# Two layers, each causal token mixing followed by a routed expert MLP

A Trainium2 kernel in raw Bass, and a series of changes to it. Each change is traced through the code, then its result is given.

The kernel is one block with five engine programs that order each other by semaphores, most of them in `Z`. In layer 0 the PE computes scores twice: p1 units fill the three banks of `ring_m`, from which the DVE takes causal row maxima, and exp units fill the three banks of `ring_e`, whose contraction also carries the negated maxima in rows 96 to 98 of `QK`. Exponentials land in two slots of `Pr`, and PV matmuls accumulate them with `V`, whose ones column gives the row sums. `m_ready`/`m_free` and `e_ready`/`e_free` guard the two rings, while the routing steps run between the attention units. Token rows are then scattered to expert slots by indirect DMA from GpSimd, multiplied by the expert weights and scattered back, and layer 1 does the same with its own mixing and experts.

## The kernel

This version passes the check below. Parts that the changes do not touch are left out, as marked.

~~~python
from contextlib import ExitStack
import numpy as np
import concourse.bass as bass
from concourse import mybir
ALU = mybir.AluOpType
ACT = mybir.ActivationFunctionType
F32 = mybir.dt.float32
BF16 = mybir.dt.bfloat16
I32 = mybir.dt.int32
AX_X = mybir.AxisListType.X
P = 128
B, S, D = 2, 1024, 128
T = B * S
NT = T // P
H, DK = 16, 8
HG = 4
NG = B * (H // HG)
QT = S // P
E = 8
I0 = 512
NB0 = 2 * T // P + E
XB0, YB0 = 8, 4
# ... lines 23 to 26 left out
HT = 6
HS = [(115 * min(k, 4) + 114 * max(k - 4, 0), 115 if k < 4 else 114) for k in range(HT)]
ROW = D + 2
BIG = 3.0e38
EPS = 1e-5
W_META, ID_META = D, D + 1
SCALE = float(DK) ** -0.5
C_ID, C_UP, C_LT, C_SEL, C_K128, C_BLK, C_SLOT, C_DUMP = 0, 128, 256, 384, 392, 408, 448, 576
C_W = 608
TWO_PI = 2.0 * float(np.pi)
# ... lines 37 to 39 left out
ROUND = 12582912.0
PI_DOWN = 3.1415925
HALF_PI = float(np.float32(np.pi / 2))
def exp_units(kt):
    return HG * (2 * min(kt, QT // 2) + max(kt - QT // 2, 0))
EXP_UNITS = exp_units(QT)
def max_tiles(k, kt):
    if kt < QT // 2:
        return k + 1, ([[7, 0], [6, 1], [5, 2], [4, 3]] if k < 1 else [[7], [4], [5], [2]])[kt]
    return k + 2, ([] if k < 0 else [[0], [6], [3], [1]][kt - QT // 2])
# ... lines 50 to 76 left out
def build(nc, x, WQ, WK, WV, WO, gate, w1, w2, w3, WomT, b_om, log_scale, gamma, beta, W1T, b1, W2T, b2,
# ... lines 78 to 80 left out
    qscr = nc.dram_tensor("q_parts", (3, P, T), BF16, kind="Internal").ap()
    kscr = nc.dram_tensor("k_parts", (H, 4, DK, T), BF16, kind="Internal").ap()
    xs = [nc.dram_tensor("slots0", (NB0 * P, ROW), F32, kind="Internal").ap(),
          nc.dram_tensor("slots1", (SLOTS1 + 2 * T, ROW), F32, kind="Internal").ap()]
    ys = [nc.dram_tensor("results0", (2 * T + NB0 * P, D), F32, kind="Internal").ap(),
          nc.dram_tensor("results1", (2 * T + SLOTS1, D), F32, kind="Internal").ap()]
    with ExitStack() as ctx:
        def sb(name, shape, dt=F32):
            return ctx.enter_context(nc.sbuf_tensor(name, shape, dt))
        def sem(name):
            return ctx.enter_context(nc.semaphore(name))
        C = sb("C", [P, C_W])
        ident = C[:, C_ID:C_ID + P]
        bc = sb("bc", [P, 4, P], BF16)
        ident_b, upper_b, before_b, ones_b = (bc[:, i, :] for i in range(4))
        ones_d = sb("ones_d", [P, P])
        ones_f = sb("ones_f", [P, P])
        idt = sb("idt", [P, 2 * NT], I32)
        rows = [sb("rows_a", [P, NT, ROW]), sb("rows_b", [P, NT, ROW])]
        xn = rows[0][:, :, 0:D]
        shared = sb("shared", [P, T])
        xnT = shared[:, :]
        attn = shared[:, :].rearrange("p (n d) -> p n d", d=D)
        stat = sb("stat", [P, NT, 6])
        mv = sb("mv", [P, NT, 2])
        rstd = sb("rstd", [P, 4, NT])
        rt = sb("rt", [P, 11, NT, E])
        rs = sb("rs", [P, 8, NT])
        sel_b = sb("sel_b", [P, 2, NT, E], BF16)
        cmp = sb("cmp", [P, NB0 * E])
        posn = sb("posn", [P, 2, NT], I32)
        blk_f = sb("blk_f", [P, 4, NB0])
        blk_e = sb("blk_e", [P, NB0], I32)
        gate_sb = sb("gate_sb", [P, 2, 32])
        AW, MW = 101 * 256, 66 * 256
        arena = sb("arena", [P, AW + MW])
        def region(at, words, dt=F32):
            a = arena[:, at:at + words]
            return a if dt is F32 else a.bitcast(dt)
        QK = region(0, 12288, BF16).rearrange("p (s j o t) -> p s j o t", s=3, j=HG, o=2)
        Pr = region(12288, 8192).rearrange("p (s j t) -> p s j t", s=2, j=HG)
        parts_q = region(12288, 3072, BF16).rearrange("p (g t) -> p g t", g=3)
        parts_k = region(12288 + 3072, 4096, BF16).rearrange("p (g t) -> p g t", g=4)
        rem = region(12288 + 7168, 1024).rearrange("p (s t) -> p s t", s=2)
        V = region(20480, NT * H * 9).rearrange("p (n h d) -> p n h d", n=NT, h=H)
        OT = region(22784, 1024)
        mrow = region(23808, 1024, BF16).rearrange("p (s t) -> p s t", s=2)
        MP = region(24832, 1024, BF16).rearrange("p (s m c) -> p s m c", s=2, m=32)
        x_in = region(AW + 12288, 2048).rearrange("p (n d) -> p n d", d=D)
        wqkv = region(AW + 14336, 512).rearrange("p (w d) -> p w d", w=4)
        masked = region(AW + 14848, 768, BF16).rearrange("p (s c) -> p s c", s=3)
        tail_mask = region(AW + 15616, 512)
        mpart = sb("mpart", [P, 32, 2])
        msm = sb("msm", [P, 4, 32])
        rc = sb("rc", [P, 4, HG])
        wo_sb = region(AW + 16160, P)
        A2 = AW
        w1_sb = region(A2, 4096)
        w3_sb = region(A2 + 4096, 4096)
        w2_sb = region(A2 + 8192, 4096)
        o = A2 + 12288
        xb0 = region(o, XB0 * ROW).rearrange("p (s c) -> p s c", s=XB0); o += XB0 * ROW
        yb0 = region(o, YB0 * ROW).rearrange("p (s c) -> p s c", s=YB0); o += YB0 * ROW
        xT0 = region(o, 256).rearrange("p (s c) -> p s c", s=2); o += 256
        sg0 = region(o, 1024).rearrange("p (s c) -> p s c", s=2); o += 1024
# ... lines 146 to 176 left out
        banks = ctx.enter_context(nc.psum_tensor("banks", [P, 8, 512], F32))
# ... lines 178 to 180 left out
        ring_e = [banks[:, i, :] for i in range(3)]
        ring_m = [banks[:, 3 + i, :] for i in range(3)]
        names = """sum_ps sum_sb ld_const ld_x ld_proj ld_moe0 ld_posr ld_L1 pads_in xn_ready xT_ps xT_sb proj_ps
            p1_done rem_done v_ps v_sb ld_gate lg_ps lg_sb selb_ready pre_ps pre_sb routed
            m_ready m_free e_ready e_free pv_done o_evac turned mp_ready mrow_ready mrow_in
            aT_ps aT_sb s_ps s_done rows_ready scattered blkpos_ready a_ps a_sb g_ps u_ps
            sg_done hid_done ht_ps ht_done y_ps y_done f_done gated ew_free om_ps om_done
            phi_ready abs_ready trig_done ctx_ready sq_done st_ps wprep cb_ps rb_diag rb_ps
            rb_sb h1_ps h1_pre h1_act h2_ps s1_done out_done dve_chain gates_exp gates_d v_ones
            r_done p2_done k_zero mem_set zero_o x2_done wg_ps wg_done el_done sqrt_in sqrt_out
            y1_done a1_ps a1_sb u1_ps g1_ps hid1_done act1_done gate_zero lt_ps lt_sb"""
        Z = {n: sem(n) for n in names.split()}
        qk_store = [sem(f"qk_store{i}") for i in range(B)]
        slot_in = [sem(f"slot_in{i}") for i in range(3)]
        xb_in = [sem(f"xb_in{i}") for i in range(XB0)]
        yb_out = [sem(f"yb_out{i}") for i in range(YB0)]
        e1_in = [sem(f"e1_in{i}") for i in range(2)]
        ld_y = [sem(f"ld_y_{i}") for i in range(2)]
        ld_y1 = [sem(f"ld_y1_{i}") for i in range(2)]
# ... lines 200 to 202 left out
        def chain(eng, name):
            count = [0]
            def link(ins):
                count[0] += 1
                ins.then_inc(Z[name], 1)
                eng.wait_ge(Z[name], count[0])
            return link
        def over_tiles(a):
            return a.unsqueeze(1).to_broadcast([P, NT, E])
        def over_experts(a):
            return a.unsqueeze(2).to_broadcast([P, NT, E])
        @block.sync
        def _(sp):
            sp.dma_start(x_in, x_t).then_inc(Z["ld_x"], 16)
            sp.dma_start(C[:, :], consts).then_inc(Z["ld_const"], 16)
            sp.dma_start(idt[:, :], ids).then_inc(Z["ld_const"], 16)
            sp.dma_start(wqkv[:, 0, :], WQ).then_inc(Z["ld_proj"], 16)
            sp.dma_start(wqkv[:, 1, :], WK).then_inc(Z["ld_proj"], 16)
            sp.dma_start(wqkv[:, 2, :], WV).then_inc(Z["ld_proj"], 16)
            sp.dma_start(wo_sb, WO).then_inc(Z["ld_proj"], 16)
            sp.wait_ge(Z["gate_zero"], 1)
            sp.dma_start(gate_sb[:, 0, 0:E], gate).then_inc(Z["ld_gate"], 16)
            sp.dma_start(gate_sb[:, 1, 0:E], router).then_inc(Z["ld_gate"], 16)
            def store_parts(b):
                cols = slice(b * S, (b + 1) * S)
                sp.wait_ge(Z["rem_done"], 4 * (b + 1))
                sp.wait_ge(Z["k_zero"], 1)
                sp.dma_start(qscr.rearrange("g p t -> p g t")[:, :, cols], parts_q[:, :, cols]).then_inc(qk_store[b], 16)
                for g in range(4):
                    sp.dma_start(bass.AP(kscr.tensor, g * DK * T + b * S, [[4 * DK * T, H], [T, DK], [1, S]]),
                                 parts_k[:, g, cols]).then_inc(qk_store[b], 16)
            def load_group(g):
# ... lines 235 to 238 left out
                if g >= 3:
                    sp.wait_ge(Z["e_ready"], EXP_UNITS * (g - 2))
                for j in range(HG):
                    h = HG * hq + j
                    for q in range(3):
                        sp.dma_start(QK[32 * q:32 * q + 32, slot, j, 0, :],
                                     bass.AP(qscr.tensor, q * P * T + h * DK * T + b * S,
                                             [[0, 4], [T, DK], [1, S]])).then_inc(slot_in[slot], 16)
                    sp.dma_start(QK[0:96, slot, j, 1, :],
                                 bass.AP(kscr.tensor, h * 4 * DK * T + b * S,
                                         [[0, 3], [T, 4 * DK], [1, S]])).then_inc(slot_in[slot], 16)
            store_parts(0)
            load_group(0)
            store_parts(1)
            sp.dma_start(xs[0], pad_rows).then_inc(Z["pads_in"], 16)
            load_group(1)
            load_group(2)
            for g in range(NG):
                sp.wait_ge(Z["mrow_ready"], 2 * (g + 1))
                for j in range(HG):
                    sp.dma_start(QK[96:99, g % 3, j, 0, :], mrow[32 * j:32 * j + 3, g % 2, :]).then_inc(Z["mrow_in"], 16)
                if 3 <= g + 2 < NG:
                    load_group(g + 2)
                if g == 0:
                    sp.dma_start(w1_sb.rearrange("p (e i) -> p e i", e=E), w1.rearrange("e h i -> h e i")).then_inc(Z["ld_moe0"], 16)
                    sp.dma_start(w3_sb.rearrange("p (e i) -> p e i", e=E), w3.rearrange("e h i -> h e i")).then_inc(Z["ld_moe0"], 16)
                    sp.dma_start(w2_sb.rearrange("p (e k h) -> p e k h", e=E, k=4),
                                 w2.rearrange("e (k p) h -> p e k h", p=P)).then_inc(Z["ld_moe0"], 16)
                    sp.dma_start(xs[1][0:SLOTS1, :], pad_rows[0:SLOTS1, :]).then_inc(Z["pads_in"], 16)
                    sp.dma_start(ys[1][0:2 * T, :], pad_rows[0:2 * T, 0:D]).then_inc(Z["pads_in"], 16)
            sp.wait_ge(Z["pv_done"], NG * QT)
# ... lines 270 to 282 left out
            def load_block(c, j):
                sp.dma_start(xb0[:, c, :], xs[0][bass.ds(j * P, P), :]).then_inc(xb_in[c], 16)
# ... lines 285 to 304 left out
            def load_slots(s, e):
                sp.dma_start(xb1[:, s, :, :],
                             xs[1][bass.ds(e * 4 * P, 4 * P), :].rearrange("(m p) c -> p m c", p=P)).then_inc(e1_in[s], 16)
            load_expert(0, 0)
            load_expert(1, 1)
            sp.wait_ge(Z["scattered"], 16 * 4 * NT)
            load_slots(0, 0)
            load_slots(1, 1)
# ... lines 313 to 324 left out
            for c in range(4):
                sp.wait_ge(Z["x2_done"], c + 1)
                sp.dma_start(out_t[:, 4 * c:4 * c + 4, :], x1[:, 4 * c:4 * c + 4, :]).then_inc(Z["out_done"], 16)
            sp.wait_ge(Z["out_done"], 64)
        @block.gpsimd
        def _(pool):
            pool.memset(parts_k[:, 3, :], 0.0).then_inc(Z["k_zero"], 1)
            pool.memset(V, 1.0).then_inc(Z["v_ones"], 1)
            pool.memset(mpart[:, :, :], -BIG).then_inc(Z["mem_set"], 1)
            pool.memset(MP, 0.0).then_inc(Z["mem_set"], 1)
            for s in range(3):
                pool.wait_ge(Z["mem_set"], 2 + s)
                pool.memset(QK[96:99, s, :, 1, :], 1.0).then_inc(Z["mem_set"], 1)
            def scatter_rows(l):
                for a in range(2):
                    if l == 1:
                        pool.wait_ge(Z["routed"], 2 + a)
                    for n in range(NT):
                        pool.indirect_dma_start(xs[l], bass.IndirectOffsetOnAxis(ap=posn[:, a, n:n + 1], axis=0),
                                                rows[a][:, n, :], None).then_inc(Z["scattered"], 16)
            pool.wait_ge(Z["pads_in"], 48)
            pool.wait_ge(Z["routed"], 1)
            pool.wait_ge(Z["rows_ready"], 1)
            scatter_rows(0)
            def scatter_results(c, j):
                pool.wait_ge(Z["y_done"], j + 1)
                pool.nop(nofuse=True)
                pool.indirect_dma_start(ys[0], bass.IndirectOffsetOnAxis(ap=yb0[:, c, ID_META:ROW].bitcast(I32), axis=0),
                                        yb0[:, c, 0:D], None).then_inc(yb_out[c], 16)
            with pool.Fori(0, NB0 // YB0) as i:
                for c in range(YB0):
                    scatter_results(c, YB0 * i + c)
            pool.wait_ge(Z["rows_ready"], 2)
            scatter_rows(1)
            with pool.Fori(0, E // 2) as i:
                for s in range(2):
                    pool.wait_ge(Z["y1_done"], 2 * i + s + 1)
                    pool.nop(nofuse=True)
                    for m in range(4):
                        pool.indirect_dma_start(
                            ys[1], bass.IndirectOffsetOnAxis(ap=yb1[:, s, m, ID_META:ROW].bitcast(I32), axis=0),
                            yb1[:, s, m, 0:D], None).then_inc(y1_out[s], 16)
        @block.scalar
        def _(act):
            def sqrt_of(times):
                act.wait_ge(Z["sqrt_in"], times)
                act.activation(rstd[:, 1, :], rstd[:, 0, :], ACT.Sqrt).then_inc(Z["sqrt_out"], 1)
            sqrt_of(1)
            act.wait_ge(Z["v_ones"], 1)
            def across_copy(c):
                act.wait_ge(Z["xT_ps"], c + 1)
                act.copy(xnT[:, 512 * c:512 * c + 512], psM[:, 0, :]).then_inc(Z["xT_sb"], 1)
            across_copy(0)
            for c in range(4):
                cols = slice(512 * c, 512 * c + 512)
                for v in (2 * c, 2 * c + 1):
                    part = (parts_q, parts_k)[v % 2]
                    act.wait_ge(Z["proj_ps"], v + 1)
                    act.copy(part[:, 0, cols], psE[:, v % 2, 0:512]).then_inc(Z["p1_done"], 1)
                if c < 3:
                    across_copy(c + 1)
                for v in (2 * c, 2 * c + 1):
                    part = (parts_q, parts_k)[v % 2]
                    act.wait_ge(Z["r_done"], v + 1)
                    act.copy(part[:, 1, cols], rem[:, v % 2, :]).then_inc(Z["p2_done"], 1)
                act.wait_ge(Z["v_ps"], c + 1)
                act.copy(V[:, 4 * c:4 * c + 4, :, 0:DK],
                         psM[:, 1, :].rearrange("p (n h d) -> p n h d", n=4, h=H)).then_inc(Z["v_sb"], 1)
            act.wait_ge(Z["xn_ready"], 1)
            act.copy(rows[1][:, :, 0:D], xn).then_inc(Z["rows_ready"], 1)
            act.wait_ge(qk_store[0], 80)
            act.wait_ge(qk_store[1], 80)
# ... lines 397 to 423 left out
            def x_copy(c, j):
                act.wait_ge(Z["a_ps"], j + 1)
                if not isinstance(j, int) or j >= 2:
                    act.wait_ge(Z["u_ps"], j - 1)
                act.copy(xT0[:, c % 2, :], psO[:, 0:P]).then_inc(Z["a_sb"], 1)
            def silu(c, j):
                act.wait_ge(Z["g_ps"], j + 1)
                if not isinstance(j, int) or j >= 2:
                    act.wait_ge(Z["hid_done"], j - 1)
                act.activation(sg0[:, c % 2, :], psE[:, c % 2, 0:512], ACT.Silu).then_inc(Z["sg_done"], 1)
            def h_copy(c, j):
                act.wait_ge(Z["ht_ps"], j + 1)
                if not isinstance(j, int) or j >= 2:
                    act.wait_ge(Z["y_ps"], j - 1)
                act.copy(hT0[:, c % 2, :], psM[:, c % 2, :]).then_inc(Z["ht_done"], 1)
# ... lines 439 to 452 left out
            def gate_half(times, c):
                act.wait_ge(Z["f_done"], 2 * times + c + 1)
                act.activation(ya[:, 8 * c:8 * c + 8, :], ya[:, 8 * c:8 * c + 8, :], ACT.Silu).then_inc(Z["gated"], 1)
# ... lines 456 to 474 left out
            def x_copy1(s, e):
                act.wait_ge(Z["a1_ps"], e + 1)
                if not isinstance(e, int) or e >= 2:
                    act.wait_ge(Z["u1_ps"], HT * (e - 1))
                act.copy(xT1[:, s, :], psM[:, 0, :]).then_inc(Z["a1_sb"], 1)
            def gelu1(e, k):
                act.wait_ge(Z["g1_ps"], HT * e + k + 1)
                if not isinstance(e, int) or HT * e + k >= 2:
                    act.wait_ge(Z["hid1_done"], HT * e + k - 1)
                act.activation(act1[0:HS[k][1], k % 2, :], psE[0:HS[k][1], k % 2, 0:512],
                               ACT.Gelu_apprx_tanh).then_inc(Z["act1_done"], 1)
# ... lines 486 to 521 left out
        def _(dve):
# ... lines 523 to 535 left out
            def root(var, times):
                dve.tensor_scalar(rstd[:, 0, :], var, EPS, None, ALU.add).then_inc(Z["sqrt_in"], 1)
                dve.wait_ge(Z["sqrt_out"], times)
                link(dve.reciprocal(rstd[:, 2, :], rstd[:, 1, :]))
                link(dve.tensor_tensor(rstd[:, 3, :], rstd[:, 2, :], rstd[:, 2, :], ALU.mult))
# ... lines 541 to 543 left out
            def first_max(values, best, onehot, t1, t2):
                link(dve.tensor_reduce(best, values, AX_X, ALU.max))
                link(dve.tensor_tensor(t1, values, over_experts(best), ALU.is_equal))
                link(dve.tensor_tensor(t1, t1, over_tiles(C[:, C_SEL:C_SEL + E]), ALU.mult))
                link(dve.tensor_reduce(t2, t1, AX_X, ALU.max))
                link(dve.tensor_tensor(onehot, t1, over_experts(t2), ALU.is_equal))
            def picked(dst, onehot, values, t):
                link(dve.tensor_tensor(t, onehot, values, ALU.mult))
                link(dve.tensor_reduce(dst, t, AX_X, ALU.add))
            R = [rt[:, i, :, :] for i in range(11)]
            r_ = [rs[:, i, :] for i in range(8)]
            tileS = [C[:, C_DUMP:C_DUMP + NT], C[:, C_DUMP + NT:C_DUMP + 2 * NT]]
            dve.memset(gate_sb[:, :, :], 0.0).then_inc(Z["gate_zero"], 1)
            dve.memset(ones_d[:, :], 1.0 / 512.0)
            link(dve.memset(ones_f[:, :], 1.0))
            dve.wait_ge(Z["ld_const"], 32)
            dve.tensor_copy(ident_b, ident)
            dve.tensor_copy(upper_b, C[:, C_UP:C_UP + P])
            dve.memset(tail_mask[:, 0:512 - P], 0.0)
            dve.tensor_copy(tail_mask[:, 512 - P:512], C[:, C_UP:C_UP + P])
            dve.tensor_copy(before_b, C[:, C_LT:C_LT + P])
            link(dve.memset(ones_b, 1.0))
            dve.wait_ge(Z["ld_x"], 16)
            layer_norm(x_in, 1)
            for c in range(4):
                cols = slice(512 * c, 512 * c + 512)
                for v in (2 * c, 2 * c + 1):
                    part = (parts_q, parts_k)[v % 2]
                    dve.wait_ge(Z["p1_done"], v + 1)
                    if v >= 2:
                        dve.wait_ge(Z["p2_done"], v - 1)
                        dve.wait_ge(Z["rem_done"], v - 1)
                    dve.tensor_tensor(rem[:, v % 2, :], psE[:, v % 2, 0:512], part[:, 0, cols],
                                      ALU.subtract).then_inc(Z["r_done"], 1)
                for v in (2 * c, 2 * c + 1):
                    part = (parts_q, parts_k)[v % 2]
                    dve.wait_ge(Z["p2_done"], v + 1)
                    dve.wait_ge(Z["r_done"], v + 1)
                    dve.tensor_tensor(part[:, 2, cols], rem[:, v % 2, :], part[:, 1, cols],
                                      ALU.subtract).then_inc(Z["rem_done"], 1)
            dve.wait_ge(Z["lg_ps"], 1)
            dve.tensor_copy(rt[:, 0, :, :], psO[:, 0:NT * E].rearrange("p (n e) -> p n e", e=E)).then_inc(Z["lg_sb"], 1)
            dve.wait_ge(Z["lg_sb"], 1)
            dve.memset(psO[:, :], 0.0).then_inc(Z["zero_o"], 1)
            def route0(part):
                if part == 0:
                    first_max(R[0], r_[0], R[2], R[4], r_[4])
                elif part == 1:
                    link(dve.scalar_tensor_tensor(R[1], R[2], -BIG, R[0], ALU.mult, ALU.add))
                    first_max(R[1], r_[1], R[3], R[4], r_[4])
                    dve.tensor_tensor(sel_b[:, 0, :, :], R[2], R[3], ALU.add).then_inc(Z["selb_ready"], 1)
                    dve.tensor_tensor(r_[2], r_[1], r_[0], ALU.subtract).then_inc(Z["gates_d"], 1)
                elif part == 2:
                    dve.wait_ge(Z["gates_exp"], 1)
                    link(dve.tensor_scalar(r_[4], r_[3], 1.0, None, ALU.add))
                    link(dve.reciprocal(r_[5], r_[4]))
                    dve.tensor_copy(rows[0][:, :, W_META], r_[5])
                    dve.tensor_tensor(rows[1][:, :, W_META], r_[3], r_[5], ALU.mult)
                    for a in range(2):
                        dve.tensor_copy(rows[a][:, :, ID_META:ROW].bitcast(I32),
                                        idt[:, NT * a:NT * a + NT].unsqueeze(2))
                elif part == 3:
                    for e in range(E):
                        ins = dve.tensor_tensor_scan(R[7][:, :, e], ones_f[:, 0:NT], R[6][:, :, e], 0.0, ALU.mult, ALU.add)
                    link(ins)
                    link(dve.tensor_tensor(R[5], R[5], R[7], ALU.add))
                    link(dve.tensor_tensor(R[5], R[5], R[6], ALU.subtract))
                    c8 = cmp[:, 0:E * 16].rearrange("p (e k) -> p e k", e=E)
                    link(dve.tensor_tensor(c8, R[7][:, NT - 1, :].unsqueeze(2).to_broadcast([P, E, 16]),
                                           C[:, C_K128:C_K128 + 16].unsqueeze(1).to_broadcast([P, E, 16]), ALU.is_gt))
                    link(dve.tensor_reduce(blk_f[:, 0, 0:E], c8, AX_X, ALU.add))
                    link(dve.tensor_tensor_scan(blk_f[:, 1, 0:E], ones_f[:, 0:E], blk_f[:, 0, 0:E], 0.0, ALU.mult, ALU.add))
                    link(dve.tensor_tensor(blk_f[:, 2, 0:E], blk_f[:, 1, 0:E], blk_f[:, 0, 0:E], ALU.subtract))
                    link(dve.tensor_scalar(blk_f[:, 2, 0:E], blk_f[:, 2, 0:E], float(P), None, ALU.mult))
                    link(dve.tensor_tensor(R[5], R[5], over_tiles(blk_f[:, 2, 0:E]), ALU.add))
                elif part == 4:
                    picked(r_[6], R[2], R[5], R[8])
                    picked(r_[7], R[3], R[5], R[8])
                    dve.tensor_copy(posn[:, 0, :], r_[6])
                    dve.tensor_copy(posn[:, 1, :], r_[7]).then_inc(Z["routed"], 1)
                else:
                    c40 = cmp[:, :].rearrange("p (j e) -> p j e", e=E)
                    link(dve.tensor_tensor(c40, C[:, C_BLK:C_BLK + NB0].unsqueeze(2).to_broadcast([P, NB0, E]),
                                           blk_f[:, 1, 0:E].unsqueeze(1).to_broadcast([P, NB0, E]), ALU.is_ge))
                    link(dve.tensor_reduce(blk_f[:, 3, :], c40, AX_X, ALU.add))
                    dve.tensor_scalar(blk_e[:, :], blk_f[:, 3, :], float(E - 1), None, ALU.min).then_inc(Z["blkpos_ready"], 1)
            unit = 0
            dve.wait_ge(Z["mem_set"], 5)
            def unit_ready():
                dve.wait_ge(Z["m_ready"], unit + 1)
                return ring_m[unit % 3]
            for k in range(-1, NG + 1):
                for step in step_plan(k):
                    if step[0] == "p1":
                        _, g, j, i, half = step
                        n = min(512, (i + 1) * P - 512 * half)
                        ps = unit_ready()
                        part = mpart[:, j * QT + i, half:half + 1]
                        if i // 4 == half:
                            ins = dve.tensor_tensor_reduce(masked[:, unit % 3, 0:n], ps[:, 0:n], tail_mask[:, 512 - n:512], 1.0, -BIG,
                                                           ALU.add, ALU.max, part)
                        else:
                            ins = dve.tensor_reduce(part, ps[:, 0:n], AX_X, ALU.max)
                        ins.then_inc(Z["m_free"], 1)
                        unit += 1
                    elif step[0] == "route":
                        route0(step[1])
                    elif step[0] == "counts":
                        ps = unit_ready()
                        dve.tensor_copy(R[5], ps[:, 0:128].rearrange("p (n e) -> p n e", e=E))
                        dve.tensor_copy(R[6], ps[:, 256:384].rearrange("p (n e) -> p n e", e=E)).then_inc(Z["pre_sb"], 1)
                        dve.wait_ge(Z["pre_sb"], 1)
                        dve.sem_inc(Z["m_free"], 1)
                        unit += 1
                    elif step[0] == "negmax":
                        g = step[1]
                        mp = MP[:, g % 2, :, :]
                        dve.wait_ge(Z["m_free"], unit)
                        link(dve.tensor_reduce(msm[:, 0, :], mpart[:, :, :], AX_X, ALU.max))
                        link(dve.tensor_scalar(mp[:, :, 0], msm[:, 0, :], -1.0, None, ALU.mult))
# ... lines 664 to 666 left out
                    elif step[0] == "maxrow":
                        _, g, half = step
                        ps = unit_ready()
                        if g >= 2:
                            dve.wait_ge(Z["mrow_in"], 64 * (g - 1))
                        dve.tensor_copy(mrow[:, g % 2, 512 * half:512 * half + 512], ps).then_inc(Z["mrow_ready"], 1)
                        dve.wait_ge(Z["mrow_ready"], 2 * g + half + 1)
                        dve.sem_inc(Z["m_free"], 1)
                        unit += 1
                    elif step[0] == "turn":
                        _, g, half = step
                        b, hq = divmod(g, H // HG)
                        ps = unit_ready().rearrange("p (n j c) -> p n j c", n=4, j=HG)
                        dve.wait_ge(Z["m_free"], unit)
                        link(dve.reciprocal(rc[:, :, :], ps[:, :, :, DK]))
                        n0 = QT * b + 4 * half
                        dve.tensor_tensor(attn[:, n0:n0 + 4, 32 * hq:32 * hq + 32].rearrange("p n (j d) -> p n j d", j=HG),
                                          ps[:, :, :, 0:DK], rc[:, :, :].unsqueeze(3).to_broadcast([P, 4, HG, DK]),
                                          ALU.mult).then_inc(Z["m_free"], 1)
                        unit += 1
            def hidden(c, j):
                dve.wait_ge(Z["sg_done"], j + 1)
                dve.wait_ge(Z["u_ps"], j + 1)
                if not isinstance(j, int) or j >= 2:
                    dve.wait_ge(Z["ht_ps"], j - 1)
                dve.tensor_tensor(hid0[:, c % 2, :], psE[:, c % 2, 512:1024], sg0[:, c % 2, :],
                                  ALU.mult).then_inc(Z["hid_done"], 1)
            def result(c, j, uses):
                dve.wait_ge(Z["y_ps"], j + 1)
                if not isinstance(uses, int) or uses:
                    dve.wait_ge(yb_out[c % YB0], 16 * uses)
                xb, yb = xb0[:, c % XB0, :], yb0[:, c % YB0, :]
                dve.tensor_scalar(yb[:, 0:D], psO[:, 512:512 + D], xb[:, W_META:ID_META], None, ALU.mult)
                dve.tensor_copy(yb[:, ID_META:ROW].bitcast(I32), xb[:, ID_META:ROW].bitcast(I32)).then_inc(Z["y_done"], 1)
# ... lines 701 to 713 left out
            def combine(sem_, value, c):
                tiles = slice(8 * c, 8 * c + 8)
                dve.wait_ge(sem_, value)
                dve.tensor_tensor(ya[:, tiles, :], ya[:, tiles, :], yb[:, tiles, :], ALU.add).then_inc(Z["f_done"], 1)
            def finish(layer, c):
                tiles = slice(4 * c, 4 * c + 4)
                dve.wait_ge(Z["gated"], 2 * layer + c // 2 + 1)
                link(dve.tensor_tensor(ya[:, tiles, :], ya[:, tiles, :], s_sb[:, tiles, :], ALU.mult))
                return dve.tensor_tensor(x1[:, tiles, :], x1[:, tiles, :], ya[:, tiles, :], ALU.add)
# ... lines 723 to 763 left out
            def pair(a):
                return a.rearrange("p (g i) e -> p g i e", i=2)
# ... lines 766 to 803 left out
            def turned_tokens():
                dve.wait_ge(Z["trig_done"], 1)
                dve.tensor_tensor(ctxT[:, 0, :], xnT, cosT, ALU.mult)
                link(dve.tensor_tensor(ctxT[:, 1, :], xnT, sinT, ALU.mult))
            def summed(c, t):
                for b in range(B):
                    cols = slice(S * b, S * b + S)
                    ins = dve.tensor_tensor_scan(t[:, cols], ones_f[:, 0:1].to_broadcast([P, S]), ctxT[:, c, cols], 0.0, ALU.mult, ALU.add)
                link(ins)
                tv = t.rearrange("p (b t) -> p b t", b=B)
                link(dve.tensor_tensor(tv, tv, rpos.unsqueeze(1).to_broadcast([P, B, S]), ALU.mult))
            def by_cosine():
                dve.tensor_tensor(ctxT[:, 2, :], tmpA, cosT, ALU.mult)
                link(dve.tensor_tensor(ctxT[:, 3, :], tmpB, cosT, ALU.mult))
            def by_sine_a():
                link(dve.tensor_tensor(tmpA, tmpA, sinT, ALU.mult))
            def by_sine_b():
                link(dve.tensor_tensor(tmpB, tmpB, sinT, ALU.mult))
            def returned_a():
                dve.tensor_tensor(ctxT[:, 2, :], ctxT[:, 2, :], tmpB, ALU.add).then_inc(Z["ctx_ready"], 1)
            def returned_b():
                dve.tensor_tensor(ctxT[:, 3, :], ctxT[:, 3, :], tmpA, ALU.subtract).then_inc(Z["ctx_ready"], 1)
# ... lines 826 to 837 left out
            def hidden1(s, e, k):
                dve.wait_ge(Z["act1_done"], HT * e + k + 1)
                dve.wait_ge(Z["u1_ps"], HT * e + k + 1)
                if not isinstance(e, int) or e >= 2:
                    dve.wait_ge(Z["ew_free"], e - 1)
                dve.tensor_tensor(hT1[0:HS[k][1], s, k, :], psE[0:HS[k][1], k % 2, 512:1024], act1[0:HS[k][1], k % 2, :],
                                  ALU.mult).then_inc(Z["hid1_done"], 1)
# ... lines 845 to 882 left out
            def scaled(u):
                c, o = divmod(u, 2)
                cols = slice(512 * c, 512 * c + 512)
                dve.wait_ge(Z["h1_ps"], u + 1)
                dve.wait_ge(Z["rb_sb"], c + 1)
                dve.tensor_tensor(h1g[:, o, cols], psE[:, u % 2, 0:512], cosT[:, cols], ALU.mult).then_inc(Z["h1_pre"], 1)
            def attended(c):
                dve.wait_ge(Z["h2_ps"], c + 1)
                tiles = slice(4 * c, 4 * c + 4)
                dve.tensor_tensor(s_sb[:, tiles, :], psM[:, c % 2, :].rearrange("p (n d) -> p n d", d=D),
                                  s_sb[:, tiles, :], ALU.add).then_inc(Z["s1_done"], 1)
                dve.wait_ge(Z["s1_done"], c + 1)
# ... lines 895 to 907 left out
        def _(pe):
            def across(n, dst):
                return pe.transpose(dst, xn[:, n, :], ident)
# ... lines 911 to 913 left out
            def across_chunk(c):
                for n in range(4):
                    ins = across(4 * c + n, psM[:, 0, P * n:P * n + P])
                ins.then_inc(Z["xT_ps"], 1)
            across_chunk(0)
            for c in range(4):
                cols = slice(512 * c, 512 * c + 512)
                pe.wait_ge(Z["xT_sb"], c + 1)
                for v in (2 * c, 2 * c + 1):
                    if v >= 2:
                        pe.wait_ge(Z["r_done"], v - 1)
                    pe.matmul(psE[:, v % 2, 0:512], wqkv[:, v % 2, :], xnT[:, cols], start=True, stop=True).then_inc(Z["proj_ps"], 1)
                if c < 3:
                    across_chunk(c + 1)
# ... lines 928 to 932 left out
                ins.then_inc(Z["v_ps"], 1)
            def logits(ps):
                for n in range(NT):
                    ins = pe.matmul(ps[:, E * n:E * n + E], xnT[:, P * n:P * n + P], gate_sb[:, 0, 0:E], start=True, stop=True)
                ins.then_inc(Z["lg_ps"], 1)
            def counts(l, n, ps):
                pe.wait_ge(Z["selb_ready"], l + 1)
                chosen = sel_b[:, 0:n // 128, :, :].rearrange("p a n e -> p (a n e)")
                pe.matmul(ps[:, 0:n], before_b, chosen, start=True, stop=True)
                pe.matmul(ps[:, 256:256 + n], ones_b, chosen, start=True, stop=True).then_inc(Z["pre_ps"], 1)
            pe.wait_ge(Z["ld_gate"], 32)
            logits(psO[:, 0:512])
            pe.wait_ge(Z["v_sb"], 4)
            pe.wait_ge(Z["rem_done"], 8)
            pe.wait_ge(Z["mem_set"], 5)
            unit = 0
            e = 0
            loaded = -1
            def unit_free():
                if unit >= 3:
                    pe.wait_ge(Z["m_free"], unit - 2)
                return ring_m[unit % 3]
            for k in range(-1, NG + 1):
                if 0 <= k < NG:
                    pe.wait_ge(Z["mrow_in"], 64 * (k + 1))
                for step in step_plan(k):
                    if step[0] == "exp":
                        _, kt, j, half = step
                        q, slot = P * kt + 512 * half, k % 3
                        n = min(512, S - q)
                        if e >= 3:
                            pe.wait_ge(Z["e_free"], e - 2)
                        ins = pe.matmul(ring_e[e % 3][:, 0:n], QK[0:99, slot, j, 1, P * kt:P * kt + P],
                                        QK[0:99, slot, j, 0, q:q + n], start=True, stop=half > 0)
                        if half == 0:
                            ins = pe.matmul(ring_e[e % 3][:, 0:P], upper_b, ident_b, start=False, stop=True)
                        ins.then_inc(Z["e_ready"], 1)
                        e += 1
                    elif step[0] == "p1":
                        _, g, j, i, half = step
                        slot = g % 3
                        if g > loaded:
                            pe.wait_ge(slot_in[slot], 256 * (g // 3 + 1))
                            loaded = g
                        n = min(512, (i + 1) * P - 512 * half)
                        ps = unit_free()
                        ins = pe.matmul(ps[:, 0:n], QK[0:96, slot, j, 0, P * i:P * i + P],
                                        QK[0:96, slot, j, 1, 512 * half:512 * half + n], start=True, stop=True)
                        ins.then_inc(Z["m_ready"], 1)
                        unit += 1
                    elif step[0] == "counts":
                        ps = unit_free()
                        counts(0, 128, ps)
                        pe.wait_ge(Z["pre_ps"], 1)
                        pe.sem_inc(Z["m_ready"], 1)
                        unit += 1
                    elif step[0] == "maxrow":
# ... lines 990 to 994 left out
                                ins = pe.matmul(ps[32 * j:32 * j + 32, P * i:P * i + P],
                                                MP[:, g % 2, j * QT + 4 * half + i, :], ident_b, start=True, stop=True)
                        ins.then_inc(Z["m_ready"], 1)
                        unit += 1
                    elif step[0] == "pv":
                        _, g, kt = step
                        b, hq = divmod(g, H // HG)
                        r = QT * g + kt
                        pe.wait_ge(Z["e_free"], EXP_UNITS * g + exp_units(kt + 1))
                        if kt == 0 and g > 0:
                            pe.wait_ge(Z["o_evac"], g)
                        elif kt == 0:
                            pe.wait_ge(Z["zero_o"], 1)
                        for half in range(kt // 4, 2):
                            q0, q1 = max(P * kt, 512 * half), 512 * half + 512
                            for j in range(HG):
                                ins = pe.matmul(psO[32 * j:32 * j + DK + 1, q0:q1], V[:, QT * b + kt, HG * hq + j, :],
                                                Pr[:, r % 2, j, q0 - P * kt:q1 - P * kt], start=(kt == 0),
                                                stop=(kt == 4 * half + 3))
                        ins.then_inc(Z["pv_done"], 1)
                    elif step[0] == "turn":
# ... lines 1016 to 1021 left out
                        ins.then_inc(Z["turned"], 1)
                        pe.wait_ge(Z["turned"], 2 * g + half + 1)
                        pe.sem_inc(Z["m_ready"], 1)
                        unit += 1
            pe.wait_ge(Z["m_free"], unit)
            for c in range(4):
                if c >= 2:
                    pe.wait_ge(Z["aT_sb"], c - 1)
                for n in range(4):
                    ins = pe.transpose(psM[:, c % 2, P * n:P * n + P], attn[:, 4 * c + n, :], ident)
                ins.then_inc(Z["aT_ps"], 1)
            for c in range(4):
                pe.wait_ge(Z["aT_sb"], max(c + 1, min(4, c + 3)))
                if c >= 2:
                    pe.wait_ge(Z["s_done"], c - 1)
                for n in range(4):
                    q = P * (4 * c + n)
                    ins = pe.matmul(psM[:, c % 2, P * n:P * n + P], attnT[:, q:q + P], wo_sb, start=True, stop=True)
                ins.then_inc(Z["s_ps"], 1)
            def turn_in(c, j, uses):
                pe.wait_ge(xb_in[c % XB0], 16 * uses)
                if not isinstance(j, int) or j >= 1:
                    pe.wait_ge(Z["a_sb"], j)
                pe.transpose(psO[:, 0:P], xb0[:, c % XB0, 0:D], ident).then_inc(Z["a_ps"], 1)
            expert = [pe.alloc_register(f"expert{c}") for c in range(4)]
            def read_expert(c, j):
                pe.reg_load(expert[c % 4], blk_e[0:1, bass.ds(j, 1)])
            def up(c, j, last=False):
                e = pe.snap(expert[c % 4], min_val=0, max_val=E - 1)
                pe.wait_ge(Z["a_sb"], j + 1)
                if not isinstance(j, int) or j >= 2:
                    pe.wait_ge(Z["sg_done"], j - 1)
                pe.matmul(psE[:, c % 2, 0:512], xT0[:, c % 2, :], w1_sb[:, bass.ds(e * 512, 512)], start=True, stop=True).then_inc(Z["g_ps"], 1)
                if not isinstance(j, int) or j >= 2:
                    pe.wait_ge(Z["hid_done"], j - 1)
                pe.matmul(psE[:, c % 2, 512:1024], xT0[:, c % 2, :], w3_sb[:, bass.ds(e * 512, 512)], start=True, stop=True).then_inc(Z["u_ps"], 1)
                if not last:
                    read_expert(c + 1, j + 1)
# ... lines 1060 to 1232 left out
_INS = ["L0_attn_x", "L0_attn_WQ", "L0_attn_WK", "L0_attn_WV", "L0_attn_WO", "L0_ffn_gate", "L0_ffn_experts_w1",
# ... lines 1234 to 1236 left out
_TURNED = {"L1_attn_W_omega", "L1_attn_W1", "L1_attn_W2"}
# ... lines 1238 to 1257 left out
def kernel(**inputs):
# ... lines 1259 to 1264 left out
    def give(name, a):
        a = _np.ascontiguousarray(a)
        arrays[f"in_{name}_dram"] = a
        args[name] = nc.dram_tensor(f"in_{name}_dram", a.shape, _mybir.dt.from_np(a.dtype), kind="ExternalInput").ap()
# ... lines 1269 to 1273 left out
    out = nc.dram_tensor("out_0_dram", (B, S, D), _mybir.dt.float32, kind="ExternalOutput").ap()
# ... lines 1275 to 1280 left out
~~~

## The check

Each version is built for the chip and then run in the instruction-level simulator with its race detector on. The run must end, and the outputs must be finite and agree with the reference within bounds. A version can fail by a data race (a PSUM bank conflict among them), a semaphore race, a deadlock, NaN or inf, wrong values, a read of memory that it has not written, or a refusal by the build. The simulator fills memory that was never written with NaN and refuses most reads of bytes that still belong to an earlier tile.

## Change 1, to the kernel above

~~~diff
--- before.py
+++ after.py
@@ -104,8 +104,8 @@
         stat = sb("stat", [P, NT, 6])
         mv = sb("mv", [P, NT, 2])
         rstd = sb("rstd", [P, 4, NT])
-        rt = sb("rt", [P, 11, NT, E])
-        rs = sb("rs", [P, 8, NT])
+        rt = sb("rt", [P, 12, NT, E])
+        rs = sb("rs", [P, 12, NT])
         sel_b = sb("sel_b", [P, 2, NT, E], BF16)
         cmp = sb("cmp", [P, NB0 * E])
         posn = sb("posn", [P, 2, NT], I32)
@@ -133,7 +133,7 @@
         mpart = sb("mpart", [P, 32, 2])
         msm = sb("msm", [P, 4, 32])
         rc = sb("rc", [P, 4, HG])
-        wo_sb = region(AW + 16160, P)
+        wo_sb = sb("wo_sb", [P, P])
         A2 = AW
         w1_sb = region(A2, 4096)
         w3_sb = region(A2 + 4096, 4096)
@@ -219,7 +219,7 @@
             sp.dma_start(wqkv[:, 0, :], WQ).then_inc(Z["ld_proj"], 16)
             sp.dma_start(wqkv[:, 1, :], WK).then_inc(Z["ld_proj"], 16)
             sp.dma_start(wqkv[:, 2, :], WV).then_inc(Z["ld_proj"], 16)
-            sp.dma_start(wo_sb, WO).then_inc(Z["ld_proj"], 16)
+            sp.dma_start(wo_sb[:, :], WO).then_inc(Z["ld_proj"], 16)
             sp.wait_ge(Z["gate_zero"], 1)
             sp.dma_start(gate_sb[:, 0, 0:E], gate).then_inc(Z["ld_gate"], 16)
             sp.dma_start(gate_sb[:, 1, 0:E], router).then_inc(Z["ld_gate"], 16)
@@ -550,8 +550,8 @@
             def picked(dst, onehot, values, t):
                 link(dve.tensor_tensor(t, onehot, values, ALU.mult))
                 link(dve.tensor_reduce(dst, t, AX_X, ALU.add))
-            R = [rt[:, i, :, :] for i in range(11)]
-            r_ = [rs[:, i, :] for i in range(8)]
+            R = [rt[:, i, :, :] for i in range(12)]
+            r_ = [rs[:, i, :] for i in range(12)]
             tileS = [C[:, C_DUMP:C_DUMP + NT], C[:, C_DUMP + NT:C_DUMP + 2 * NT]]
             dve.memset(gate_sb[:, :, :], 0.0).then_inc(Z["gate_zero"], 1)
             dve.memset(ones_d[:, :], 1.0 / 512.0)
@@ -559,8 +559,6 @@
             dve.wait_ge(Z["ld_const"], 32)
             dve.tensor_copy(ident_b, ident)
             dve.tensor_copy(upper_b, C[:, C_UP:C_UP + P])
-            dve.memset(tail_mask[:, 0:512 - P], 0.0)
-            dve.tensor_copy(tail_mask[:, 512 - P:512], C[:, C_UP:C_UP + P])
             dve.tensor_copy(before_b, C[:, C_LT:C_LT + P])
             link(dve.memset(ones_b, 1.0))
             dve.wait_ge(Z["ld_x"], 16)
@@ -638,13 +636,8 @@
                         _, g, j, i, half = step
                         n = min(512, (i + 1) * P - 512 * half)
                         ps = unit_ready()
-                        part = mpart[:, j * QT + i, half:half + 1]
-                        if i // 4 == half:
-                            ins = dve.tensor_tensor_reduce(masked[:, unit % 3, 0:n], ps[:, 0:n], tail_mask[:, 512 - n:512], 1.0, -BIG,
-                                                           ALU.add, ALU.max, part)
-                        else:
-                            ins = dve.tensor_reduce(part, ps[:, 0:n], AX_X, ALU.max)
-                        ins.then_inc(Z["m_free"], 1)
+                        dve.tensor_reduce(mpart[:, j * QT + i, half:half + 1], ps[:, 0:n], AX_X,
+                                          ALU.max).then_inc(Z["m_free"], 1)
                         unit += 1
                     elif step[0] == "route":
                         route0(step[1])
@@ -975,9 +968,12 @@
                             pe.wait_ge(slot_in[slot], 256 * (g // 3 + 1))
                             loaded = g
                         n = min(512, (i + 1) * P - 512 * half)
+                        diag = i // 4 == half
                         ps = unit_free()
                         ins = pe.matmul(ps[:, 0:n], QK[0:96, slot, j, 0, P * i:P * i + P],
-                                        QK[0:96, slot, j, 1, 512 * half:512 * half + n], start=True, stop=True)
+                                        QK[0:96, slot, j, 1, 512 * half:512 * half + n], start=True, stop=not diag)
+                        if diag:
+                            ins = pe.matmul(ps[:, n - P:n], ident_b, upper_b, start=False, stop=True)
                         ins.then_inc(Z["m_ready"], 1)
                         unit += 1
                     elif step[0] == "counts":
@@ -1036,7 +1032,7 @@
                     pe.wait_ge(Z["s_done"], c - 1)
                 for n in range(4):
                     q = P * (4 * c + n)
-                    ins = pe.matmul(psM[:, c % 2, P * n:P * n + P], attnT[:, q:q + P], wo_sb, start=True, stop=True)
+                    ins = pe.matmul(psM[:, c % 2, P * n:P * n + P], attnT[:, q:q + P], wo_sb[:, :], start=True, stop=True)
                 ins.then_inc(Z["s_ps"], 1)
             def turn_in(c, j, uses):
                 pe.wait_ge(xb_in[c % XB0], 16 * uses)
~~~

The change applies the p1 causal mask with a second PE matmul of `ident_b` and `upper_b` instead of the DVE `tail_mask` add, moves `wo_sb` into its own tensor, and enlarges `rt` and `rs`. Two things are to be checked: whether the `start=False` matmul adds the right mask to exactly the diagonal columns `ps[:, n - P:n]`, and whether the enlarged and added tensors fit in SBUF.

`pe.matmul(ps[:, n - P:n], ident_b, upper_b, start=False, stop=True)` computes `ident_b.T @ upper_b`, which is `upper_b`, the bf16 copy of `C[:, C_UP:C_UP + P]`. On the diagonal n is 128, 256, 384 or 512, and the removed `tail_mask[:, 512 - n:512]` put those 128 columns on the same `n - P` to `n`. The Trainium skill's PSUM page says a matmul without `first_mm` adds where the bit is set; the `start=True` matmul has just set it on columns 0 to n of that bank. `m_ready` rides on the second matmul, and the TensorE page has matmuls complete in program order. `pe.wait_ge(Z["rem_done"], 8)`, ahead of the loop, waits on DVE work queued behind the copies into `bc`.

`rt` grows by 512 bytes per partition, `rs` by 256, and `wo_sb` takes 512. The printed `sb` calls then total 212,448 bytes. The skill's SBUF page leaves about 208 KiB, some 212,800 bytes, so about 350 remain for any calls in the lines left out.

Verdict: it passes the check.

Result: the version passed the check.

## Change 2, to the kernel above

This one passes the check and is taken as given; some later changes start from it.

~~~diff
--- before.py
+++ after.py
@@ -187,7 +187,7 @@
             sg_done hid_done ht_ps ht_done y_ps y_done f_done gated ew_free om_ps om_done
             phi_ready abs_ready trig_done ctx_ready sq_done st_ps wprep cb_ps rb_diag rb_ps
             rb_sb h1_ps h1_pre h1_act h2_ps s1_done out_done dve_chain gates_exp gates_d v_ones
-            r_done p2_done k_zero mem_set zero_o x2_done wg_ps wg_done el_done sqrt_in sqrt_out
+            tri_done r_done p2_done k_zero mem_set zero_o x2_done wg_ps wg_done el_done sqrt_in sqrt_out
             y1_done a1_ps a1_sb u1_ps g1_ps hid1_done act1_done gate_zero lt_ps lt_sb"""
         Z = {n: sem(n) for n in names.split()}
         qk_store = [sem(f"qk_store{i}") for i in range(B)]
@@ -219,7 +219,7 @@
             sp.dma_start(wqkv[:, 0, :], WQ).then_inc(Z["ld_proj"], 16)
             sp.dma_start(wqkv[:, 1, :], WK).then_inc(Z["ld_proj"], 16)
             sp.dma_start(wqkv[:, 2, :], WV).then_inc(Z["ld_proj"], 16)
-            sp.dma_start(wo_sb, WO).then_inc(Z["ld_proj"], 16)
+            sp.dma_start(wo_sb[:, :], WO).then_inc(Z["ld_proj"], 16)
             sp.wait_ge(Z["gate_zero"], 1)
             sp.dma_start(gate_sb[:, 0, 0:E], gate).then_inc(Z["ld_gate"], 16)
             sp.dma_start(gate_sb[:, 1, 0:E], router).then_inc(Z["ld_gate"], 16)
~~~

## Change 3, on top of change 2

~~~diff
--- before.py
+++ after.py
@@ -91,8 +91,8 @@
             return ctx.enter_context(nc.semaphore(name))
         C = sb("C", [P, C_W])
         ident = C[:, C_ID:C_ID + P]
-        bc = sb("bc", [P, 4, P], BF16)
-        ident_b, upper_b, before_b, ones_b = (bc[:, i, :] for i in range(4))
+        bc = sb("bc", [P, 3, P], BF16)
+        ident_b, before_b, ones_b = (bc[:, i, :] for i in range(3))
         ones_d = sb("ones_d", [P, P])
         ones_f = sb("ones_f", [P, P])
         idt = sb("idt", [P, 2 * NT], I32)
@@ -112,7 +112,7 @@
         blk_f = sb("blk_f", [P, 4, NB0])
         blk_e = sb("blk_e", [P, NB0], I32)
         gate_sb = sb("gate_sb", [P, 2, 32])
-        AW, MW = 101 * 256, 66 * 256
+        AW, MW = 101 * 256, 64 * 256
         arena = sb("arena", [P, AW + MW])
         def region(at, words, dt=F32):
             a = arena[:, at:at + words]
@@ -219,7 +219,7 @@
             sp.dma_start(wqkv[:, 0, :], WQ).then_inc(Z["ld_proj"], 16)
             sp.dma_start(wqkv[:, 1, :], WK).then_inc(Z["ld_proj"], 16)
             sp.dma_start(wqkv[:, 2, :], WV).then_inc(Z["ld_proj"], 16)
-            sp.dma_start(wo_sb[:, :], WO).then_inc(Z["ld_proj"], 16)
+            sp.dma_start(wo_sb, WO).then_inc(Z["ld_proj"], 16)
             sp.wait_ge(Z["gate_zero"], 1)
             sp.dma_start(gate_sb[:, 0, 0:E], gate).then_inc(Z["ld_gate"], 16)
             sp.dma_start(gate_sb[:, 1, 0:E], router).then_inc(Z["ld_gate"], 16)
@@ -335,17 +335,27 @@
             for s in range(3):
                 pool.wait_ge(Z["mem_set"], 2 + s)
                 pool.memset(QK[96:99, s, :, 1, :], 1.0).then_inc(Z["mem_set"], 1)
-            def scatter_rows(l):
-                for a in range(2):
-                    if l == 1:
-                        pool.wait_ge(Z["routed"], 2 + a)
-                    for n in range(NT):
-                        pool.indirect_dma_start(xs[l], bass.IndirectOffsetOnAxis(ap=posn[:, a, n:n + 1], axis=0),
-                                                rows[a][:, n, :], None).then_inc(Z["scattered"], 16)
-            pool.wait_ge(Z["pads_in"], 48)
-            pool.wait_ge(Z["routed"], 1)
-            pool.wait_ge(Z["rows_ready"], 1)
-            scatter_rows(0)
+            def scatter_row(l, a, n):
+                pool.indirect_dma_start(xs[l], bass.IndirectOffsetOnAxis(ap=posn[:, a, n:n + 1], axis=0),
+                                        rows[a][:, n, :], None).then_inc(Z["scattered"], 16)
+            def keep_causal(g, kt):
+                r = QT * g + kt
+                pool.wait_ge(Z["e_free"], EXP_UNITS * g + exp_units(kt) + (HG - 1) * (2 if kt < QT // 2 else 1) + 1)
+                tri = Pr[:, r % 2, :, 0:P]
+                pool.affine_select(tri, tri, [[0, HG], [1, P]], ALU.is_ge, 0.0, base=0,
+                                   channel_multiplier=-1).then_inc(Z["tri_done"], 1)
+            for g in range(NG):
+                for kt in range(QT):
+                    keep_causal(g, kt)
+                    r = QT * g + kt - 56
+                    if r == 0:
+                        pool.wait_ge(Z["pads_in"], 48)
+                        pool.wait_ge(Z["routed"], 1)
+                        pool.wait_ge(Z["rows_ready"], 1)
+                    if 0 <= r < 32:
+                        scatter_row(0, r // NT, r % NT)
+            for r in range(NG * QT - 56, 32):
+                scatter_row(0, r // NT, r % NT)
             def scatter_results(c, j):
                 pool.wait_ge(Z["y_done"], j + 1)
                 pool.nop(nofuse=True)
@@ -355,7 +365,10 @@
                 for c in range(YB0):
                     scatter_results(c, YB0 * i + c)
             pool.wait_ge(Z["rows_ready"], 2)
-            scatter_rows(1)
+            for a in range(2):
+                pool.wait_ge(Z["routed"], 2 + a)
+                for n in range(NT):
+                    scatter_row(1, a, n)
             with pool.Fori(0, E // 2) as i:
                 for s in range(2):
                     pool.wait_ge(Z["y1_done"], 2 * i + s + 1)
@@ -558,7 +571,6 @@
             link(dve.memset(ones_f[:, :], 1.0))
             dve.wait_ge(Z["ld_const"], 32)
             dve.tensor_copy(ident_b, ident)
-            dve.tensor_copy(upper_b, C[:, C_UP:C_UP + P])
             dve.memset(tail_mask[:, 0:512 - P], 0.0)
             dve.tensor_copy(tail_mask[:, 512 - P:512], C[:, C_UP:C_UP + P])
             dve.tensor_copy(before_b, C[:, C_LT:C_LT + P])
@@ -963,9 +975,7 @@
                         if e >= 3:
                             pe.wait_ge(Z["e_free"], e - 2)
                         ins = pe.matmul(ring_e[e % 3][:, 0:n], QK[0:99, slot, j, 1, P * kt:P * kt + P],
-                                        QK[0:99, slot, j, 0, q:q + n], start=True, stop=half > 0)
-                        if half == 0:
-                            ins = pe.matmul(ring_e[e % 3][:, 0:P], upper_b, ident_b, start=False, stop=True)
+                                        QK[0:99, slot, j, 0, q:q + n], start=True, stop=True)
                         ins.then_inc(Z["e_ready"], 1)
                         e += 1
                     elif step[0] == "p1":
@@ -1001,6 +1011,7 @@
                         b, hq = divmod(g, H // HG)
                         r = QT * g + kt
                         pe.wait_ge(Z["e_free"], EXP_UNITS * g + exp_units(kt + 1))
+                        pe.wait_ge(Z["tri_done"], r + 1)
                         if kt == 0 and g > 0:
                             pe.wait_ge(Z["o_evac"], g)
                         elif kt == 0:
~~~

The change replaces the PE causal mask on the exp scores with a GpSimd `affine_select` on `Pr`, interleaves the layer-0 scatters with it, drops `upper_b` and shortens `arena`. Two things are to be checked: whether every `region` view ends within `AW + MW` at the new `MW`, and whether the `e_free` count in `keep_causal` covers all four heads' writes of the diagonal columns.

`wo_sb = region(AW + 16160, P)` ends at `AW + 16288`, `tail_mask` at `AW + 16128`, and `sg0` at `AW + 15128`. `MW` is now 16384, so these printed views fit. For kt below 4 a key tile has eight exp units and `keep_causal` waits for 3 * 2 + 1 = 7 of them. Whether they run head by head or half by half, the eighth is half 1 of head 3, whose columns start at 512, outside `0:P`. From kt = 4 there are four units and all four are awaited.

The removed matmul added the transpose of `upper_b` to `ring_e[e % 3][:, 0:P]` before the exponential. The subtracted maximum still comes from p1, where `tail_mask` hides later keys, and reaches the scores through `QK[96:99, ...]`. It bounds only keys up to the query. Query 0 has one such key, so its other 127 exponents are unbounded, and above 88.7 an fp32 exponential is inf. That inf is produced before `affine_select` may start, since it waits on `e_free`. The select would put 0.0 there on a chip; the check still meets the inf.

Verdict: it produces NaN or inf.

Result: the version produced NaN or inf.

~~~text
NonfiniteError: dt.float32@banks_set:[[4096, 128], [1, 512]]_acted has 49 nonfinite elements, 0.07476806640625%
~~~

## Change 4, on top of change 1

~~~diff
--- before.py
+++ after.py
@@ -133,7 +133,7 @@
         mpart = sb("mpart", [P, 32, 2])
         msm = sb("msm", [P, 4, 32])
         rc = sb("rc", [P, 4, HG])
-        wo_sb = sb("wo_sb", [P, P])
+        wo_sb = region(AW + 16160, P)
         A2 = AW
         w1_sb = region(A2, 4096)
         w3_sb = region(A2 + 4096, 4096)
@@ -187,7 +187,7 @@
             sg_done hid_done ht_ps ht_done y_ps y_done f_done gated ew_free om_ps om_done
             phi_ready abs_ready trig_done ctx_ready sq_done st_ps wprep cb_ps rb_diag rb_ps
             rb_sb h1_ps h1_pre h1_act h2_ps s1_done out_done dve_chain gates_exp gates_d v_ones
-            r_done p2_done k_zero mem_set zero_o x2_done wg_ps wg_done el_done sqrt_in sqrt_out
+            tri_done r_done p2_done k_zero mem_set zero_o x2_done wg_ps wg_done el_done sqrt_in sqrt_out
             y1_done a1_ps a1_sb u1_ps g1_ps hid1_done act1_done gate_zero lt_ps lt_sb"""
         Z = {n: sem(n) for n in names.split()}
         qk_store = [sem(f"qk_store{i}") for i in range(B)]
@@ -219,7 +219,7 @@
             sp.dma_start(wqkv[:, 0, :], WQ).then_inc(Z["ld_proj"], 16)
             sp.dma_start(wqkv[:, 1, :], WK).then_inc(Z["ld_proj"], 16)
             sp.dma_start(wqkv[:, 2, :], WV).then_inc(Z["ld_proj"], 16)
-            sp.dma_start(wo_sb[:, :], WO).then_inc(Z["ld_proj"], 16)
+            sp.dma_start(wo_sb, WO).then_inc(Z["ld_proj"], 16)
             sp.wait_ge(Z["gate_zero"], 1)
             sp.dma_start(gate_sb[:, 0, 0:E], gate).then_inc(Z["ld_gate"], 16)
             sp.dma_start(gate_sb[:, 1, 0:E], router).then_inc(Z["ld_gate"], 16)
~~~

The change places `wo_sb` back in `arena` at `AW + 16160`, passes it unsliced to the `WO` load, and adds the semaphore name `tri_done`. Two things are to be checked: whether the bytes of `wo_sb` in `arena` hold `WO` unchanged from the load until the output-projection matmuls, and whether the remaining `wo_sb[:, :]` in `pe.matmul` is a valid slice of the `region` view.

`wo_sb = region(AW + 16160, P)` covers words `AW + 16160` to `AW + 16288` of an arena that ends at `AW + 16896`. Of the printed views, `MP` ends at 25856, which is `AW`; `w1_sb`, `w3_sb` and `w2_sb` end by `AW + 12288`; `wqkv` at `AW + 14848`; `sg0` at `AW + 15128`; `tail_mask` at `AW + 16128`. None reaches word `AW + 16160`. The definition and the load are those of the printed kernel, which passes with them. The version it starts from adds no writer to `arena` and removes those of `tail_mask` and `masked`. The `WO` load still adds its 16 to `ld_proj`, so the matmuls read `WO` intact.

`region` returns `arena[:, at:at + words]` for fp32, a two-dimensional view of 128 by 128. Such a view is sliced as a matmul operand elsewhere, in `w1_sb[:, bass.ds(e * 512, 512)]`, and passed whole to a DMA, in the printed kernel's `sp.dma_start(wo_sb, WO)`. `wo_sb[:, :]` therefore keeps start, shape and dtype. `tri_done` is neither incremented nor awaited.

Verdict: it passes the check.

Result: the version passed the check.

## Change 5, on top of change 2

~~~diff
--- before.py
+++ after.py
@@ -91,8 +91,8 @@
             return ctx.enter_context(nc.semaphore(name))
         C = sb("C", [P, C_W])
         ident = C[:, C_ID:C_ID + P]
-        bc = sb("bc", [P, 4, P], BF16)
-        ident_b, upper_b, before_b, ones_b = (bc[:, i, :] for i in range(4))
+        bc = sb("bc", [P, 3, P], BF16)
+        ident_b, before_b, ones_b = (bc[:, i, :] for i in range(3))
         ones_d = sb("ones_d", [P, P])
         ones_f = sb("ones_f", [P, P])
         idt = sb("idt", [P, 2 * NT], I32)
@@ -112,7 +112,9 @@
         blk_f = sb("blk_f", [P, 4, NB0])
         blk_e = sb("blk_e", [P, NB0], I32)
         gate_sb = sb("gate_sb", [P, 2, 32])
-        AW, MW = 101 * 256, 66 * 256
+        tail_mask = sb("tail_mask", [P, 512])
+        masked = sb("masked", [P, 512], BF16)
+        AW, MW = 101 * 256, 64 * 256
         arena = sb("arena", [P, AW + MW])
         def region(at, words, dt=F32):
             a = arena[:, at:at + words]
@@ -128,8 +130,6 @@
         MP = region(24832, 1024, BF16).rearrange("p (s m c) -> p s m c", s=2, m=32)
         x_in = region(AW + 12288, 2048).rearrange("p (n d) -> p n d", d=D)
         wqkv = region(AW + 14336, 512).rearrange("p (w d) -> p w d", w=4)
-        masked = region(AW + 14848, 768, BF16).rearrange("p (s c) -> p s c", s=3)
-        tail_mask = region(AW + 15616, 512)
         mpart = sb("mpart", [P, 32, 2])
         msm = sb("msm", [P, 4, 32])
         rc = sb("rc", [P, 4, HG])
@@ -219,7 +219,7 @@
             sp.dma_start(wqkv[:, 0, :], WQ).then_inc(Z["ld_proj"], 16)
             sp.dma_start(wqkv[:, 1, :], WK).then_inc(Z["ld_proj"], 16)
             sp.dma_start(wqkv[:, 2, :], WV).then_inc(Z["ld_proj"], 16)
-            sp.dma_start(wo_sb[:, :], WO).then_inc(Z["ld_proj"], 16)
+            sp.dma_start(wo_sb, WO).then_inc(Z["ld_proj"], 16)
             sp.wait_ge(Z["gate_zero"], 1)
             sp.dma_start(gate_sb[:, 0, 0:E], gate).then_inc(Z["ld_gate"], 16)
             sp.dma_start(gate_sb[:, 1, 0:E], router).then_inc(Z["ld_gate"], 16)
@@ -335,17 +335,27 @@
             for s in range(3):
                 pool.wait_ge(Z["mem_set"], 2 + s)
                 pool.memset(QK[96:99, s, :, 1, :], 1.0).then_inc(Z["mem_set"], 1)
-            def scatter_rows(l):
-                for a in range(2):
-                    if l == 1:
-                        pool.wait_ge(Z["routed"], 2 + a)
-                    for n in range(NT):
-                        pool.indirect_dma_start(xs[l], bass.IndirectOffsetOnAxis(ap=posn[:, a, n:n + 1], axis=0),
-                                                rows[a][:, n, :], None).then_inc(Z["scattered"], 16)
-            pool.wait_ge(Z["pads_in"], 48)
-            pool.wait_ge(Z["routed"], 1)
-            pool.wait_ge(Z["rows_ready"], 1)
-            scatter_rows(0)
+            def scatter_row(l, a, n):
+                pool.indirect_dma_start(xs[l], bass.IndirectOffsetOnAxis(ap=posn[:, a, n:n + 1], axis=0),
+                                        rows[a][:, n, :], None).then_inc(Z["scattered"], 16)
+            def keep_causal(g, kt):
+                r = QT * g + kt
+                pool.wait_ge(Z["e_free"], EXP_UNITS * g + exp_units(kt) + (HG - 1) * (2 if kt < QT // 2 else 1) + 1)
+                tri = Pr[:, r % 2, :, 0:P]
+                pool.affine_select(tri, tri, [[0, HG], [1, P]], ALU.is_ge, 0.0, base=0,
+                                   channel_multiplier=-1).then_inc(Z["tri_done"], 1)
+            for g in range(NG):
+                for kt in range(QT):
+                    keep_causal(g, kt)
+                    r = QT * g + kt - 56
+                    if r == 0:
+                        pool.wait_ge(Z["pads_in"], 48)
+                        pool.wait_ge(Z["routed"], 1)
+                        pool.wait_ge(Z["rows_ready"], 1)
+                    if 0 <= r < 32:
+                        scatter_row(0, r // NT, r % NT)
+            for r in range(NG * QT - 56, 32):
+                scatter_row(0, r // NT, r % NT)
             def scatter_results(c, j):
                 pool.wait_ge(Z["y_done"], j + 1)
                 pool.nop(nofuse=True)
@@ -355,7 +365,10 @@
                 for c in range(YB0):
                     scatter_results(c, YB0 * i + c)
             pool.wait_ge(Z["rows_ready"], 2)
-            scatter_rows(1)
+            for a in range(2):
+                pool.wait_ge(Z["routed"], 2 + a)
+                for n in range(NT):
+                    scatter_row(1, a, n)
             with pool.Fori(0, E // 2) as i:
                 for s in range(2):
                     pool.wait_ge(Z["y1_done"], 2 * i + s + 1)
@@ -558,7 +571,6 @@
             link(dve.memset(ones_f[:, :], 1.0))
             dve.wait_ge(Z["ld_const"], 32)
             dve.tensor_copy(ident_b, ident)
-            dve.tensor_copy(upper_b, C[:, C_UP:C_UP + P])
             dve.memset(tail_mask[:, 0:512 - P], 0.0)
             dve.tensor_copy(tail_mask[:, 512 - P:512], C[:, C_UP:C_UP + P])
             dve.tensor_copy(before_b, C[:, C_LT:C_LT + P])
@@ -640,7 +652,7 @@
                         ps = unit_ready()
                         part = mpart[:, j * QT + i, half:half + 1]
                         if i // 4 == half:
-                            ins = dve.tensor_tensor_reduce(masked[:, unit % 3, 0:n], ps[:, 0:n], tail_mask[:, 512 - n:512], 1.0, -BIG,
+                            ins = dve.tensor_tensor_reduce(masked[:, 0:n], ps[:, 0:n], tail_mask[:, 512 - n:512], 1.0, -BIG,
                                                            ALU.add, ALU.max, part)
                         else:
                             ins = dve.tensor_reduce(part, ps[:, 0:n], AX_X, ALU.max)
@@ -963,9 +975,7 @@
                         if e >= 3:
                             pe.wait_ge(Z["e_free"], e - 2)
                         ins = pe.matmul(ring_e[e % 3][:, 0:n], QK[0:99, slot, j, 1, P * kt:P * kt + P],
-                                        QK[0:99, slot, j, 0, q:q + n], start=True, stop=half > 0)
-                        if half == 0:
-                            ins = pe.matmul(ring_e[e % 3][:, 0:P], upper_b, ident_b, start=False, stop=True)
+                                        QK[0:99, slot, j, 0, q:q + n], start=True, stop=True)
                         ins.then_inc(Z["e_ready"], 1)
                         e += 1
                     elif step[0] == "p1":
@@ -1001,6 +1011,7 @@
                         b, hq = divmod(g, H // HG)
                         r = QT * g + kt
                         pe.wait_ge(Z["e_free"], EXP_UNITS * g + exp_units(kt + 1))
+                        pe.wait_ge(Z["tri_done"], r + 1)
                         if kt == 0 and g > 0:
                             pe.wait_ge(Z["o_evac"], g)
                         elif kt == 0:
~~~

The change masks the exp scores with a GpSimd `affine_select` on `Pr`, interleaves layer-0 scatters, drops `upper_b`, shortens `arena`, and gives `tail_mask` and a single-slot `masked` their own tensors. Two things are to be checked: whether the `e_free` count in `keep_causal` covers every diagonal write, and whether successive `tensor_tensor_reduce` writes to the one `masked` buffer are ordered as the race detector requires.

`keep_causal` waits, for kt below 4, until 3 * 2 + 1 = 7 of the tile's eight exp units are freed; head by head or half by half, the eighth is half 1 of head 3, whose columns start at 512. From kt = 4 it waits for all four. Every diagonal write is covered.

`masked[:, 0:n]` now starts at the same byte for every unit. Before unit u `unit_ready` waits only for `m_ready` at u + 1, and the PE gives that after `m_free` at u − 2, and only from u = 3. So these waits put unit u behind unit u − 3, not behind u − 1 or u − 2. `max_tiles(-1, 0)` pairs tiles 7 and 0: three units per head, of which tile 7's half 1 (n = 512) and tile 0 (n = 128) are diagonal. With four heads, eight of these twelve units write columns 0 to 128 of `masked`, so in any order two of them lie at most two units apart, which `unit_ready` does not order: a write-write race.

No printed line reads `masked`, so a chip loses nothing; the race detector objects. Dropping the `upper_b` matmul also leaves future scores unmasked in the exponential, free to overflow, but exp units start at k = 0, behind these units.

Verdict: it fails with a data race.

Result: the version failed with a data race.

~~~text
RaceCondition: Single-core race (core 0)
WRITE(masked) without proper synchronization with prior op WRITE(masked) which is DVE instruction #82, but this WRITE is only synchronized with DVE instructions through #79.
Prior Instruction I-2574 : DVE TENSOR_TENSOR_REDUCE_ADD_MAX wait:S[m_ready]>=2 out=[dt.bfloat16@masked_set:[[512, 128], [1, 512]], dt.float32@mpart_set+15:[[64, 128], [1, 1]]] in=[dt.float32@banks_set+2048:[[4096, 128], [1, 512]], dt.float32@tail_mask_set:[[512, 128], [1, 512]], -300000000000000000000000000000000000000, 1] isa_opcode=174 verify=True op_name=TENSOR_TENSOR_REDUCE_ADD_MAX rd1_en=True subdim=0 shape=CustomDveShape.TTSS imm2=0.0 row=1 perf_max=0 stateful=False 
[cut]
~~~

## Change 6, to the kernel above

~~~diff
--- before.py
+++ after.py
@@ -559,8 +559,6 @@
             dve.wait_ge(Z["ld_const"], 32)
             dve.tensor_copy(ident_b, ident)
             dve.tensor_copy(upper_b, C[:, C_UP:C_UP + P])
-            dve.memset(tail_mask[:, 0:512 - P], 0.0)
-            dve.tensor_copy(tail_mask[:, 512 - P:512], C[:, C_UP:C_UP + P])
             dve.tensor_copy(before_b, C[:, C_LT:C_LT + P])
             link(dve.memset(ones_b, 1.0))
             dve.wait_ge(Z["ld_x"], 16)
~~~

The change removes the DVE `memset` and `tensor_copy` that fill `tail_mask`. Two things are to be checked: whether the `dve_chain` link that follows still orders the copies into `bc` ahead of their readers, and whether every column of `tail_mask` read by `tensor_tensor_reduce` in the p1 step holds the mask value by then.

`link(dve.memset(ones_b, 1.0))` still follows the copies into `ident_b`, `upper_b` and `before_b`. `link` counts only the instructions passed to it, and neither removed line was passed to it, so each later `dve_chain` wait keeps its count. The DVE still stops on that memset, queued behind the three copies, before `layer_norm`, so the order of `bc` holds.

`tail_mask` is `region(AW + 15616, 512)`, words `AW + 15616` to `AW + 16128`. The two removed lines were its only printed writers: the `memset` filled columns 0 to 384 and the `tensor_copy` columns 384 to 512. Its printed neighbours do not reach in: `masked` ends at `AW + 15616`, `wo_sb` starts at `AW + 16160`, and `x_in`, `wqkv` and `sg0` end lower still.

The p1 step still passes `tail_mask[:, 512 - n:512]` to `tensor_tensor_reduce` when `i // 4 == half`, with n from 128 to 512. `unit_ready()` orders the scores in `ps` and puts nothing in `tail_mask`. The first diagonal unit therefore reads bytes of `arena` that nothing has written; on a chip, leftover bytes would take the mask's place.

Verdict: it reads memory that it has not written, or goes out of bounds.

Result: the version read memory that it had not written, or went out of bounds.

~~~text
RuntimeError: Attempt to read data for sbuf tensor arena (id: 25) accessed memory that's uninitialized
~~~
